# A change to a kernel

A Trainium2 kernel in raw Bass. Each change is traced through the code before it is run; then its result is given, and at the end why.

## The inputs

The reference program's inputs, by name, type and shape:

~~~text
x: float32 [16, 512, 512]
ctx_1024: float32 [16, 512, 512]
mask_Bx1xSxS2_fk1: float32 [16, 1, 512, 512]
L0_xattn_Wq: float32 [512, 1024]
L0_xattn_bq: float32 [1024]
L0_xattn_Wk: float32 [512, 1024]
L0_xattn_bk: float32 [1024]
L0_xattn_Wv: float32 [512, 1024]
L0_xattn_bv: float32 [1024]
L0_xattn_Wo: float32 [1024, 512]
L0_xattn_bo: float32 [512]
L0_xattn_gamma: float32 [512]
L0_xattn_beta: float32 [512]
~~~

## The kernel

This version passes the check below.

~~~python
from contextlib import ExitStack
import concourse.bass as bass
from concourse import mybir
F32 = mybir.dt.float32
F32R = mybir.dt.float32r
ALU = mybir.AluOpType
ACT = mybir.ActivationFunctionType
P = 128
B, S, D = 16, 512, 512
H, DH = 16, 64
GROUPS = 2
GH = H // GROUPS
GW = GH * DH
PAIRS = GH // 2
QT, KT, DT = S // P, S // P, D // P
SCORE_SCALE = 1.0 / 8.0
LN_EPS = 1e-05
RAW_SLOTS = 4
NX = QT + KT
NSTAGED = NX + KT
DMA = 16
SCORE_BANKS, PT_BANKS, FREE_STAGES = 2, 2, 2
CTX_BANKS = 1
FILL_SCHEDULE = [
    (0, 1, "K", 2), (0, 3, "B", 0), (0, 4, "B", 1), (0, 5, "B", 2), (0, 6, "B", 3),
    (1, 1, "Q", 2),
    (2, 0, "K", 3), (2, 2, "Q", 3),
    (3, 0, "X", 0), (3, 1, "X", 1), (3, 2, "X", 2), (3, 3, "X", 3),
    (3, 4, "X", 4), (3, 5, "X", 5), (3, 6, "X", 6), (3, 7, "X", 7),
    (4, 1, "K", 0), (4, 4, "A", 0), (4, 6, "A", 1),
    (5, 0, "Q", 0), (5, 2, "A", 2), (5, 4, "A", 3),
    (6, 0, "K", 1), (6, 2, "Q", 1),
    (7, 4, "V", 0), (7, 5, "V", 1), (7, 6, "V", 2), (7, 7, "V", 3),
]
FILL_BANKS = 3
FILL_BANK = {(kind, k): n % FILL_BANKS for n, (_, _, kind, k) in enumerate(FILL_SCHEDULE)}
def is_ahead(kind, k):
    return kind in "XV" or (kind in "KQ" and k < 2)
def fills(slot, step, first, last):
    for s, t, kind, k in FILL_SCHEDULE:
        if (s, t) != (slot, step):
            continue
        if (kind == "B" and first) or (is_ahead(kind, k) and last):
            continue
        yield kind, k
def cross_attention(nc, x, c, mask, wq, bq, wk, bk, wv, bv, wo, bo, gamma, beta, out):
    ctx = ExitStack()
    with ctx:
        def sb(name, shape, dt=F32):
            return ctx.enter_context(nc.sbuf_tensor(name, shape, dt))
        def ps(name, shape):
            return ctx.enter_context(nc.psum_tensor(name, shape, F32))
        def sem(name):
            return ctx.enter_context(nc.semaphore(name))
        partial = nc.dram_tensor("partial", (B, S, D), F32, kind="Internal").ap()
        w_hi = {w: sb(f"w{w}_hi", [P, DT, GW], F32R) for w in "qkv"}
        w_lo = {w: sb(f"w{w}_lo", [P, DT, GW], F32R) for w in "qkv"}
        w_hi["o"] = sb("wo_hi", [P, PAIRS, D], F32R)
        w_lo["o"] = sb("wo_lo", [P, PAIRS, D], F32R)
        xT = {t: (sb(f"{t}T_hi", [P, DT, S], F32R), sb(f"{t}T_lo", [P, DT, S], F32R)) for t in "cx"}
        q_stack = sb("q_stack", [P, 2, 2, S], F32R)
        k_twice = sb("k_twice", [P, 2, 2, 2, S], F32R)
        v_sb = sb("v_sb", [P, KT, 2 * GW], F32R)
        mask_sb = sb("mask_sb", [P, QT, S])
        acc = sb("acc", [P, QT, D])
        raw = sb("raw", [P, RAW_SLOTS, D])
        stage = sb("stage", [P, 2, S])
        probs = sb("probs", [P, 2, QT, S])
        pT_hi = sb("pT_hi", [P, KT, S], F32R)
        pT_lo = sb("pT_lo", [P, KT, S], F32R)
        ctxT_hi = sb("ctxT_hi", [P, 2, S], F32R)
        ctxT_lo = sb("ctxT_lo", [P, 2, S], F32R)
        ctxT = sb("ctxT", [P, S])
        gamma_b, beta_b, bo_b = sb("gamma_b", [P, D]), sb("beta_b", [P, D]), sb("bo_b", [P, D])
        ident = sb("ident", [P, P])
        bias_col = {n: sb(f"b{n}_col", [P, GROUPS * PAIRS]) for n in "qkv"}
        row_max, neg_max = sb("row_max", [P, 2, QT]), sb("neg_max", [P, 2, QT])
        row_sum, inv_sum = sb("row_sum", [P, 2, QT]), sb("inv_sum", [P, 2, QT])
        stats, moments = sb("stats", [P, QT, 6]), sb("moments", [P, QT, 2])
        eps4, half4 = sb("eps4", [P, QT]), sb("half4", [P, QT])
        var_eps, rstd = sb("var_eps", [P, QT]), sb("rstd", [P, QT])
        score_ps = ps("score_ps", [P, SCORE_BANKS, S])
        pT_ps = ps("pT_ps", [P, PT_BANKS, S])
        ctx_ps = ps("ctx_ps", [P, S])
        fill_ps = ps("fill_ps", [P, FILL_BANKS, S])
        consts_in = sem("consts_in")
        consts_set = sem("consts_set")
        w_in = {w: sem(f"w_in_{w}") for w in "qkvo"}
        w_hi_done = sem("w_hi_done")
        w_split = sem("w_split")
        raw_in = [sem(f"raw_in{r}") for r in range(RAW_SLOTS)]
        mask_in = [sem(f"mask_in{q}") for q in range(QT)]
        acc_in = [sem(f"acc_in{q}") for q in range(QT)]
        stored = [sem(f"stored{q}") for q in range(QT)]
        x_ready = sem("x_ready")
        v_ready = sem("v_ready")
        staged = sem("staged")
        stage_hi = sem("stage_hi")
        stage_split = sem("stage_split")
        qk_ready = sem("qk_ready")
        qk_hi = sem("qk_hi")
        qk_lo = sem("qk_lo")
        k_dup = [[sem(f"k_dup{i}{a}") for a in "ab"] for i in range(2)]
        s_ready = sem("s_ready")
        masked = sem("masked")
        max_negated = sem("max_negated")
        exp_done = sem("exp_done")
        sum_inverted = sem("sum_inverted")
        p_ready = sem("p_ready")
        t_ready = sem("t_ready")
        pT_hi_done = sem("pT_hi_done")
        pT_split = sem("pT_split")
        pv_ready = sem("pv_ready")
        ctx_crossed = sem("ctx_crossed")
        ctx_added = sem("ctx_added")
        ctx_hi_done = sem("ctx_hi_done")
        ctx_split = sem("ctx_split")
        out_ready = sem("out_ready")
        acc_added = sem("acc_added")
        bo_added = sem("bo_added")
        stats_done = sem("stats_done")
        moments_done = sem("moments_done")
        eps_added = sem("eps_added")
        rstd_done = sem("rstd_done")
        centered = sem("centered")
        normed = sem("normed")
        waits_passed = sem("waits_passed")
        def staged_no(n, kind, k):
            return n * NSTAGED + (k if kind == "X" else NX + k) + 1
        def qk_no(n, kind, p):
            return n * 2 * PAIRS + 2 * p + (kind == "Q") + 1
        def out_no(n, kind, q):
            return n * 2 * QT + (q if kind == "A" else QT + q) + 1
        def fill_read(n, kind, k):
            if kind in "XV":
                return staged, staged_no(n, kind, k)
            if kind in "KQ":
                return qk_lo, qk_no(n, kind, k)
            return acc_added, out_no(n, kind, k)
        def batch_of(it, kind, k):
            if kind == "B":
                return it - 1
            return it + 1 if is_ahead(kind, k) else it
        def batches(eng, prologue, body, epilogue):
            for g in range(GROUPS):
                prologue(g)
                body(g, 0, True, False)
                with eng.Fori(1, B - 1) as b:
                    body(g, b, False, False)
                body(g, B - 1, False, True)
                epilogue(g)
        def wait_alone(eng, semaphore, value):
            eng.wait_ge(semaphore, value)
            if not isinstance(value, int):
                eng.sem_inc(waits_passed, 1)
        def head_at(it, h, last):
            if h < GH:
                return it, h
            return (None, None) if last else (it + 1, h - GH)
        def v_part(tile, lo):
            view = v_sb[:, tile, :].rearrange("p (j a e) -> p j a e", a=4, e=DH)
            return view[:, :, 1:3, :] if lo else view[:, :, 0:4:3, :]
        block = ctx.enter_context(nc.Block())
        @block.sync
        def _(sp):
            for n, vec in (("q", bq), ("k", bk), ("v", bv)):
                with nc.allow_non_contiguous_dma(reason="once, 1024 values to columns"):
                    sp.dma_start(bias_col[n][:, :], vec.rearrange("(j p) -> p j", p=P)).then_inc(consts_in, DMA)
            for dst, vec in ((gamma_b, gamma), (beta_b, beta), (bo_b, bo)):
                sp.dma_start(dst[:, :], vec.partition_broadcast(P)).then_inc(consts_in, DMA)
            def load_raw(n, b, j):
                if isinstance(n, int) and n * NX + j < RAW_SLOTS:
                    pass
                else:
                    sp.wait_ge(x_ready, n * NX + j - RAW_SLOTS + 1)
                src, t = (c, j) if j < KT else (x, j - KT)
                sp.dma_start(raw[:, j % RAW_SLOTS, :], src[b, t * P:(t + 1) * P, :]).then_inc(
                    raw_in[j % RAW_SLOTS], DMA)
            def load_mask(n, b, q):
                if not (isinstance(n, int) and n == 0):
                    sp.wait_ge(masked, (n * GH - 1) * QT + q + 1 + SCORE_BANKS)
                sp.dma_start(mask_sb[:, q, :], mask[b, 0, q * P:(q + 1) * P, :]).then_inc(mask_in[q], DMA)
            def load_acc(g, it, b, q):
                if not (isinstance(it, int) and it == 0):
                    sp.wait_ge(stored[q], it * DMA)
                src = (x, partial)[g]
                sp.dma_start(acc[:, q, :], src[b, q * P:(q + 1) * P, :]).then_inc(acc_in[q], DMA)
            def store(g, it, b, q):
                if g == 0:
                    sp.wait_ge(acc_added, out_no(it, "B", q))
                else:
                    sp.wait_ge(normed, (it - B) * QT + q + 1)
                dst = (partial, out)[g]
                sp.dma_start(dst[b, q * P:(q + 1) * P, :], acc[:, q, :]).then_inc(stored[q], DMA)
            def prologue(g):
                if g:
                    sp.wait_ge(out_ready, out_no(g * B - 1, "B", QT - 1))
                cols = slice(g * GW, (g + 1) * GW)
                for i, (w, mat) in enumerate((("q", wq), ("k", wk), ("v", wv), ("o", wo))):
                    if i >= 2:
                        sp.wait_ge(w_split, 4 * g + i - 1)
                    src = mat[cols, :].rearrange("(j p) n -> p j n", p=P) if w == "o" else \
                        mat[:, cols].rearrange("(j p) n -> p j n", p=P)
                    sp.dma_start(probs[:, i % 2, :, :], src).then_inc(w_in[w], DMA)
                    if i < 2:
                        for j in range(4 * i, 4 * i + 4):
                            if i == 0:
                                load_raw(g * B, 0, j)
                for j in range(RAW_SLOTS, NX):
                    load_raw(g * B, 0, j)
                for q in range(QT):
                    load_mask(g * B, 0, q)
            def body(g, b, first, last):
                it = b + g * B
                if not last:
                    for j in range(RAW_SLOTS):
                        load_raw(it + 1, b + 1, j)
                for q in range(QT):
                    if not first:
                        store(g, it - 1, b - 1, q)
                if g == 0:
                    for q in range(QT):
                        load_acc(g, it, b, q)
                if not last:
                    for j in range(RAW_SLOTS, NX):
                        load_raw(it + 1, b + 1, j)
                if g == 1:
                    for q in range(QT):
                        load_acc(g, it, b, q)
                if not last:
                    for q in range(QT):
                        load_mask(it + 1, b + 1, q)
            def epilogue(g):
                for q in range(QT):
                    store(g, g * B + B - 1, B - 1, q)
            batches(sp, prologue, body, epilogue)
            for q in range(QT):
                sp.wait_ge(stored[q], GROUPS * B * DMA)
        @block.tensor
        def _(pe):
            def three_products(bank, lhs, rhs, tiles, more=None):
                todo = [(a, r, t) for t in tiles for a, r in ((0, 0), (1, 0), (0, 1))]
                for n, (a, r, t) in enumerate(todo):
                    mm = nc.tensor.matmul(bank, lhs(a, t), rhs(r, t), start=(n == 0), stop=(n == len(todo) - 1))
                return mm
            def fill(n, kind, k, free):
                if free is not None:
                    pe.wait_ge(*free)
                bank = fill_ps[:, FILL_BANK[kind, k], :]
                if kind == "X":
                    pe.wait_ge(raw_in[k % RAW_SLOTS], (n * (NX // RAW_SLOTS) + k // RAW_SLOTS + 1) * DMA)
                    for t in range(DT):
                        mm = nc.tensor.transpose(bank[:, t * P:(t + 1) * P], raw[:, k % RAW_SLOTS, t * P:(t + 1) * P],
                                                 ident[:, :])
                    mm.then_inc(x_ready, 1)
                elif kind in "KQ":
                    if k == 0:
                        pe.wait_ge(stage_split, staged_no(n, "X", NX - 1 if kind == "Q" else KT - 1) + FREE_STAGES)
                    w = kind.lower()
                    act = xT["x" if kind == "Q" else "c"]
                    three_products(bank, lambda a, t: (w_hi, w_lo)[a][w][:, t, k * P:(k + 1) * P],
                                   lambda r, t: act[r][:, t, :], range(DT)).then_inc(qk_ready, 1)
                elif kind == "V":
                    three_products(bank, lambda a, t: xT["c"][a][:, t, k * P:(k + 1) * P],
                                   lambda r, t: (w_hi, w_lo)[r]["v"][:, t, :], range(DT)).then_inc(v_ready, 1)
                else:
                    pair0 = 0 if kind == "A" else 2
                    if k == 0:
                        pe.wait_ge(ctx_split, n * PAIRS + pair0 + 2)
                    three_products(bank, lambda a, t: (ctxT_hi, ctxT_lo)[a][:, t % 2, k * P:(k + 1) * P],
                                   lambda r, t: (w_hi, w_lo)[r]["o"][:, t, :], (pair0, pair0 + 1)).then_inc(out_ready, 1)
            def scores(n, h, q):
                par, ab = (h // 2) % 2, h % 2
                if q == 0:
                    pe.wait_ge(qk_lo, qk_no(n, "Q", h // 2))
                    pe.wait_ge(k_dup[par][ab], (n * 2 + h // 4 + 1) * DMA)
                pe.wait_ge(masked, (n * GH + h) * QT + q + 1)
                bank = score_ps[:, q % SCORE_BANKS, :]
                qs = q_stack[:, par, ab, q * P:(q + 1) * P]
                nc.tensor.matmul(bank, qs, k_twice[:, par, ab, 0, :], start=True, stop=False)
                nc.tensor.matmul(bank, qs, k_twice[:, par, ab, 1, :], start=False, stop=True).then_inc(s_ready, 1)
            def transposes(it, h, t):
                if t == 0:
                    pe.wait_ge(p_ready, (it * GH + h + 1) * QT)
                pe.wait_ge(pT_split, (it * GH + h) * KT + t + 1)
                for q in range(QT):
                    mm = nc.tensor.transpose(pT_ps[:, t % PT_BANKS, q * P:(q + 1) * P],
                                             probs[:, h % 2, q, t * P:(t + 1) * P], ident[:, :])
                mm.then_inc(t_ready, 1)
            def values(it, h, t):
                if h == 0 and t == 0:
                    pe.wait_ge(stage_split, staged_no(it, "V", KT - 1) + FREE_STAGES)
                if t == 0:
                    pe.wait_ge(ctx_added, it * GH + h + 1)
                pe.wait_ge(pT_split, (it * GH + h) * KT + t + 1 + PT_BANKS)
                v = v_sb[:, t, h * P:(h + 1) * P]
                nc.tensor.matmul(ctx_ps[:, :], v, pT_hi[:, t, :], start=(t == 0), stop=False)
                mm = nc.tensor.matmul(ctx_ps[:, :], v, pT_lo[:, t, :], start=False, stop=(t == KT - 1))
                if t == KT - 1:
                    mm.then_inc(pv_ready, 1)
            users = {}
            def prologue(g):
                n = g * B
                if g == 0:
                    pe.wait_ge(consts_set, 4)
                users.clear()
                for kind, k in [("X", j) for j in range(NX)] + [("K", 0), ("Q", 0), ("K", 1), ("Q", 1)] + \
                        [("V", t) for t in range(KT)]:
                    bank = FILL_BANK[kind, k]
                    free = users.get(bank)
                    if free is None and g:
                        free = (acc_added, out_no(n - 1, "B", QT - 1))
                    if (kind, k) == ("K", 0):
                        pe.wait_ge(w_split, 4 * g + 4)
                    fill(n, kind, k, free)
                    users[bank] = fill_read(n, kind, k)
                for h in range(2):
                    for q in range(QT):
                        scores(n, h, q)
            def body(g, b, first, last):
                it = b + g * B
                users.clear()
                users.update((FILL_BANK["V", t], fill_read(it, "V", t)) for t in range(KT))
                for slot in range(GH):
                    for step in range(8):
                        if step < 4:
                            transposes(it, slot, step)
                        else:
                            values(it, slot, step - 4)
                            n, h = head_at(it, slot + 2, last)
                            if n is not None:
                                scores(n, h, step - 4)
                        for kind, k in fills(slot, step, first, last):
                            n = batch_of(it, kind, k)
                            bank = FILL_BANK[kind, k]
                            fill(n, kind, k, users[bank])
                            users[bank] = fill_read(n, kind, k)
            def epilogue(g):
                it = g * B + B - 1
                for q in range(QT):
                    bank = FILL_BANK["B", q]
                    fill(it, "B", q, users[bank])
                    users[bank] = fill_read(it, "B", q)
            batches(pe, prologue, body, epilogue)
        @block.scalar
        def _(act):
            def evacuate(n, kind, k):
                bank = fill_ps[:, FILL_BANK[kind, k], :]
                if kind in "XV":
                    i = staged_no(n, kind, k)
                    act.wait_ge(*((x_ready, n * NX + k + 1) if kind == "X" else (v_ready, n * KT + k + 1)))
                    act.wait_ge(stage_split, i)
                    slot = (k if kind == "X" else NX + k) % 2
                    nc.scalar.activation(stage[:, slot, :], bank, ACT.Copy).then_inc(staged, 1)
                elif kind in "KQ":
                    act.wait_ge(qk_ready, qk_no(n, kind, k))
                    for ab, part in ((0, slice(0, DH)), (1, slice(DH, P))):
                        dst = k_twice[part, k % 2, ab, 0, :] if kind == "K" else q_stack[part, k % 2, ab, :]
                        last = nc.scalar.activation(dst, bank[part, :], ACT.Identity,
                                                    bias=bias_of(kind, n, k)[part, :])
                    last.then_inc(qk_hi, 1)
            group = [0]
            def bias_of(kind, n, k):
                col = group[0] * PAIRS + k
                return bias_col[kind.lower()][:, col:col + 1]
            def duplicate_keys(n, p):
                act.wait_ge(qk_lo, qk_no(n, "K", p))
                for ab, (a, z) in ((0, (slice(0, DH), slice(DH, P))), (1, (slice(DH, P), slice(0, DH)))):
                    act.dma_start(k_twice[z, p % 2, ab, :, :].bitcast(F32),
                                  k_twice[a, p % 2, ab, :, :].bitcast(F32)).then_inc(k_dup[p % 2][ab], DMA)
            def exponentials(n, h, half):
                act.wait_ge(max_negated, (n * GH + h) * 2 + half + 1)
                for q in (2 * half, 2 * half + 1):
                    nc.scalar.activation(probs[:, h % 2, q, :], probs[:, h % 2, q, :], ACT.Exp,
                                         bias=neg_max[:, h % 2, q:q + 1],
                                         accum_out=row_sum[:, h % 2, q:q + 1]).then_inc(exp_done, 1)
            def transposed_hi(it, h, t):
                act.wait_ge(t_ready, (it * GH + h) * KT + t + 1)
                nc.scalar.activation(pT_hi[:, t, :], pT_ps[:, t % PT_BANKS, :], ACT.Copy).then_inc(pT_hi_done, 1)
            def cross(it, h):
                act.wait_ge(pv_ready, it * GH + h + 1)
                if h % 2 == 0 and not (isinstance(it, int) and it == 0 and h == 0):
                    act.wait_ge(ctx_split, it * PAIRS + h // 2)
                dst, src = (slice(0, DH), slice(DH, P)) if h % 2 == 0 else (slice(DH, P), slice(0, DH))
                nc.scalar.activation(ctxT[dst, :], ctx_ps[src, :], ACT.Copy).then_inc(ctx_crossed, 1)
            def prologue(g):
                group[0] = g
                if g == 0:
                    act.wait_ge(consts_in, 6 * DMA)
                n = g * B
                for i, w in enumerate("qkvo"):
                    act.wait_ge(w_in[w], (g + 1) * DMA)
                    nc.scalar.activation(w_hi[w][:, :, :], probs[:, i % 2, :, :], ACT.Copy).then_inc(w_hi_done, 1)
                for j in range(NX):
                    evacuate(n, "X", j)
                for p in range(2):
                    evacuate(n, "K", p)
                    duplicate_keys(n, p)
                    evacuate(n, "Q", p)
                for t in range(KT):
                    evacuate(n, "V", t)
                exponentials(n, 0, 0)
                exponentials(n, 0, 1)
                exponentials(n, 1, 0)
            def body(g, b, first, last):
                it = b + g * B
                for slot in range(GH):
                    for step in range(8):
                        if step < 4:
                            transposed_hi(it, slot, step)
                        if step == 0 and slot > 0:
                            cross(it, slot - 1)
                        for at, ahead, half in ((1, 1, 1), (7, 2, 0)):
                            n, h = head_at(it, slot + ahead, last)
                            if step == at and n is not None:
                                exponentials(n, h, half)
                        for kind, k in fills(slot, step, first, last):
                            evacuate(batch_of(it, kind, k), kind, k)
                            if kind == "K":
                                duplicate_keys(batch_of(it, kind, k), k)
                cross(it, GH - 1)
            batches(act, prologue, body, lambda g: None)
        @block.vector
        def _(dve):
            nc.vector.sem_inc(masked, SCORE_BANKS)
            nc.vector.sem_inc(pT_split, PT_BANKS)
            nc.vector.sem_inc(ctx_added, CTX_BANKS)
            group = [0]
            def mask_and_max(n, h, q):
                if h == 0:
                    dve.wait_ge(mask_in[q], (n + 1) * DMA)
                wait_alone(dve, s_ready, (n * GH + h) * QT + q + 1)
                nc.vector.tensor_tensor_reduce(
                    out=probs[:, h % 2, q, :], in0=score_ps[:, q % SCORE_BANKS, :], in1=mask_sb[:, q, :],
                    scale=SCORE_SCALE, scalar=-3.0e38, op0=ALU.mult, op1=ALU.max,
                    accum_out=row_max[:, h % 2, q:q + 1]).then_inc(masked, 1)
            def invert_sums(n, h, half):
                dve.wait_ge(exp_done, (n * GH + h) * QT + 2 * half + 2)
                cols = slice(2 * half, 2 * half + 2)
                nc.vector.reciprocal(inv_sum[:, h % 2, cols], row_sum[:, h % 2, cols]).then_inc(sum_inverted, 1)
            def transposed_lo(it, h, t):
                dve.wait_ge(pT_hi_done, (it * GH + h) * KT + t + 1)
                nc.vector.tensor_tensor(pT_lo[:, t, :], pT_ps[:, t % PT_BANKS, :], pT_hi[:, t, :],
                                        ALU.subtract).then_inc(pT_split, 1)
            def add_context(it, h):
                dve.wait_ge(ctx_crossed, it * GH + h + 1)
                part = slice(0, DH) if h % 2 == 0 else slice(DH, P)
                col = group[0] * PAIRS + h // 2
                nc.vector.scalar_tensor_tensor(
                    out=ctxT[part, :], in0=ctx_ps[part, :], scalar=bias_col["v"][part, col:col + 1],
                    in1=ctxT[part, :], op0=ALU.add, op1=ALU.add).then_inc(ctx_added, 1)
            def evacuate(n, kind, k):
                bank = fill_ps[:, FILL_BANK[kind, k], :]
                if kind in "KQ":
                    dve.wait_ge(qk_hi, qk_no(n, kind, k))
                    col = group[0] * PAIRS + k
                    for ab, part, other in ((0, slice(0, DH), slice(DH, P)), (1, slice(DH, P), slice(0, DH))):
                        hi = k_twice[part, k % 2, ab, 0, :] if kind == "K" else q_stack[part, k % 2, ab, :]
                        lo = k_twice[part, k % 2, ab, 1, :] if kind == "K" else q_stack[other, k % 2, ab, :]
                        last = nc.vector.scalar_tensor_tensor(
                            out=lo, in0=bank[part, :], scalar=bias_col[kind.lower()][part, col:col + 1], in1=hi,
                            op0=ALU.add, op1=ALU.subtract)
                    last.then_inc(qk_lo, 1)
                elif kind in "AB":
                    dve.wait_ge(out_ready, out_no(n, kind, k))
                    if kind == "A":
                        dve.wait_ge(acc_in[k], (n + 1) * DMA)
                        if group[0] == 0:
                            dve.wait_ge(bo_added, n * QT + k + 1)
                    else:
                        dve.wait_ge(acc_added, out_no(n, "A", k))
                    nc.vector.tensor_tensor(acc[:, k, :], bank, acc[:, k, :], ALU.add).then_inc(acc_added, 1)
            def layer_norm(it, slot, step):
                n = it - B
                if slot == 1 and step < 4:
                    dve.wait_ge(acc_added, out_no(it, "B", step))
                    nc.vector.bn_stats(stats[:, step, :], acc[:, step, :]).then_inc(stats_done, 1)
                elif slot == 1:
                    q = step - 4
                    wait_alone(dve, stats_done, n * QT + q + 1)
                    nc.vector.bn_aggr(moments[:, q, :], stats[:, q, :]).then_inc(moments_done, 1)
                elif slot == 2 and step < 4:
                    dve.wait_ge(moments_done, (n + 1) * QT)
                    nc.vector.scalar_tensor_tensor(
                        out=acc[:, step, :], in0=acc[:, step, :], scalar=moments[:, step, 0:1], in1=gamma_b[:, :],
                        op0=ALU.subtract, op1=ALU.mult).then_inc(centered, 1)
                elif slot == 2:
                    q = step - 4
                    dve.wait_ge(rstd_done, n + 1)
                    dve.wait_ge(centered, n * QT + q + 1)
                    nc.vector.scalar_tensor_tensor(
                        out=acc[:, q, :], in0=acc[:, q, :], scalar=rstd[:, q:q + 1], in1=beta_b[:, :],
                        op0=ALU.mult, op1=ALU.add).then_inc(normed, 1)
            def prologue(g):
                group[0] = g
                if g == 0:
                    dve.wait_ge(consts_in, 6 * DMA)
                n = g * B
                for i, w in enumerate("qkvo"):
                    dve.wait_ge(w_hi_done, 4 * g + i + 1)
                    nc.vector.tensor_tensor(w_lo[w][:, :, :], probs[:, i % 2, :, :], w_hi[w][:, :, :],
                                            ALU.subtract).then_inc(w_split, 1)
                for p in range(2):
                    evacuate(n, "K", p)
                    evacuate(n, "Q", p)
                for h in range(2):
                    for q in range(QT):
                        mask_and_max(n, h, q)
                    if h == 0:
                        invert_sums(n, 0, 0)
                        invert_sums(n, 0, 1)
            def body(g, b, first, last):
                it = b + g * B
                for slot in range(GH):
                    for step in range(8):
                        if step < 4:
                            transposed_lo(it, slot, step)
                        elif head_at(it, slot + 2, last)[0] is not None:
                            mask_and_max(*head_at(it, slot + 2, last), step - 4)
                        if step == 1 and slot > 0:
                            add_context(it, slot - 1)
                        n, h = head_at(it, slot + 1, last)
                        if n is not None and step in (1, 3):
                            invert_sums(n, h, (step - 1) // 2)
                        for kind, k in fills(slot, step, first, last):
                            evacuate(batch_of(it, kind, k), kind, k)
                        if g == 1 and not first and slot in (1, 2):
                            layer_norm(it - 1, slot, step)
                add_context(it, GH - 1)
            def epilogue(g):
                it = g * B + B - 1
                for q in range(QT):
                    evacuate(it, "B", q)
                if g == 1:
                    for slot in (1, 2):
                        for step in range(8):
                            layer_norm(it, slot, step)
            batches(dve, prologue, body, epilogue)
        @block.gpsimd
        def _(pool):
            nc.gpsimd.sem_inc(stage_split, FREE_STAGES)
            nc.gpsimd.memset(ident[:, :], 0.0).then_inc(consts_set, 1)
            nc.gpsimd.memset(eps4[:, :], LN_EPS).then_inc(consts_set, 1)
            nc.gpsimd.memset(half4[:, :], -0.5).then_inc(consts_set, 1)
            pool.wait_ge(consts_set, 3)
            nc.gpsimd.affine_select(out=ident[:, :], in_=ident[:, :], compare_op=ALU.not_equal, fill=1.0, base=0,
                                    pattern=[[-1, P]], channel_multiplier=1).then_inc(consts_set, 1)
            def split_staged(n, kind, k):
                i = staged_no(n, kind, k)
                wait_alone(pool, staged, i)
                if kind == "X":
                    hi, lo = (z[:, :, (k % KT) * P:(k % KT + 1) * P] for z in xT["c" if k < KT else "x"])
                    src = stage[:, k % 2, :].rearrange("p (t s) -> p t s", t=DT)
                else:
                    hi, lo = v_part(k, False), v_part(k, True)
                    src = stage[:, (NX + k) % 2, :].rearrange("p (j a e) -> p j a e", a=2, e=DH)
                nc.gpsimd.tensor_scalar(hi, src, 1.0, 1.0, ALU.mult, ALU.mult).then_inc(stage_hi, 1)
                pool.wait_ge(stage_hi, i)
                nc.gpsimd.tensor_tensor(lo, src, hi, ALU.subtract).then_inc(stage_split, 1)
            def negate_max(n, h, half):
                wait_alone(pool, masked, (n * GH + h) * QT + 2 * half + 2 + SCORE_BANKS)
                cols = slice(2 * half, 2 * half + 2)
                nc.gpsimd.tensor_scalar(neg_max[:, h % 2, cols], row_max[:, h % 2, cols], -1.0, 1.0, ALU.mult,
                                        ALU.mult).then_inc(max_negated, 1)
            def normalize(n, h, half):
                wait_alone(pool, sum_inverted, (n * GH + h) * 2 + half + 1)
                for q in (2 * half, 2 * half + 1):
                    nc.gpsimd.tensor_scalar(probs[:, h % 2, q, :], probs[:, h % 2, q, :], inv_sum[:, h % 2, q:q + 1],
                                            1.0, ALU.mult, ALU.mult).then_inc(p_ready, 1)
            def split_context(it, p):
                i = it * PAIRS + p + 1
                wait_alone(pool, ctx_added, it * GH + 2 * p + 2 + CTX_BANKS)
                nc.gpsimd.tensor_scalar(ctxT_hi[:, p % 2, :], ctxT[:, :], 1.0, 1.0, ALU.mult,
                                        ALU.mult).then_inc(ctx_hi_done, 1)
                pool.wait_ge(ctx_hi_done, i)
                nc.gpsimd.tensor_tensor(ctxT_lo[:, p % 2, :], ctxT[:, :], ctxT_hi[:, p % 2, :],
                                        ALU.subtract).then_inc(ctx_split, 1)
            def add_bo(it, q):
                pool.wait_ge(acc_in[q], (it + 1) * DMA)
                nc.gpsimd.tensor_tensor(acc[:, q, :], acc[:, q, :], bo_b[:, :], ALU.add).then_inc(bo_added, 1)
            def inverse_deviation(it):
                n = it - B
                pool.wait_ge(moments_done, (n + 1) * QT)
                nc.gpsimd.tensor_tensor(var_eps[:, :], moments[:, :, 1], eps4[:, :], ALU.add).then_inc(eps_added, 1)
                pool.wait_ge(eps_added, n + 1)
                nc.gpsimd.tensor_tensor(rstd[:, :], var_eps[:, :], half4[:, :], ALU.pow).then_inc(rstd_done, 1)
            def prologue(g):
                if g == 0:
                    pool.wait_ge(consts_in, 6 * DMA)
                n = g * B
                for j in range(NX):
                    split_staged(n, "X", j)
                for t in range(KT):
                    split_staged(n, "V", t)
                for half in range(2):
                    negate_max(n, 0, half)
                for half in range(2):
                    normalize(n, 0, half)
                negate_max(n, 1, 0)
            def body(g, b, first, last):
                it = b + g * B
                for slot in range(GH):
                    for step in range(8):
                        for at, ahead, work, half in ((0, 1, negate_max, 1), (2, 1, normalize, 0),
                                                      (4, 1, normalize, 1), (6, 2, negate_max, 0)):
                            n, h = head_at(it, slot + ahead, last)
                            if step == at and n is not None:
                                work(n, h, half)
                        if step == 2 and slot in (2, 4, 6):
                            split_context(it, slot // 2 - 1)
                        if g == 0 and slot == 3 and step < 4:
                            add_bo(it, step)
                        if g == 1 and not first and slot == 2 and step == 0:
                            inverse_deviation(it - 1)
                        for kind, k in fills(slot, step, first, last):
                            if kind in "XV":
                                split_staged(batch_of(it, kind, k), kind, k)
                split_context(it, PAIRS - 1)
            def epilogue(g):
                if g == 1:
                    inverse_deviation(g * B + B - 1)
            batches(pool, prologue, body, epilogue)
_INS = ['x', 'ctx_1024', 'mask_Bx1xSxS2_fk1', 'L0_xattn_Wq', 'L0_xattn_bq', 'L0_xattn_Wk', 'L0_xattn_bk',
        'L0_xattn_Wv', 'L0_xattn_bv', 'L0_xattn_Wo', 'L0_xattn_bo', 'L0_xattn_gamma', 'L0_xattn_beta']
def kernel(**inputs):
    import numpy as _np
    import concourse.bacc as _bacc
    from concourse import mybir as _mybir
    from concourse.bass_utils import run_bass_kernel_spmd as _run
    nc = _bacc.Bacc("TRN2", target_bir_lowering=False, num_devices=1, dynamic_dma_scratch_size=1024)
    arrays, args = {}, []
    for name in _INS:
        a = _np.ascontiguousarray(inputs[name])
        arrays[f"in_{name}"] = a
        args.append(nc.dram_tensor(f"in_{name}", a.shape, _mybir.dt.from_np(a.dtype), kind="ExternalInput").ap())
    args.append(nc.dram_tensor("out_0", (B, S, D), F32, kind="ExternalOutput").ap())
    cross_attention(nc, *args)
    r = _run(nc, [arrays], core_ids=[0])
    return r.results[0]["out_0"]
~~~

## The check

Each version is built for the chip and then run in the instruction-level simulator with its race detector on. The run must end, and the outputs must be finite and agree with the reference within bounds. A version can fail by a data race, a semaphore race, a deadlock, NaN or inf, wrong values, a read of memory that it has not written, or a refusal by the build. The simulator fills memory that was never written with NaN and refuses most reads of bytes that still belong to an earlier tile.

## Change 1, to the kernel above

~~~diff
--- before.py
+++ after.py
@@ -21,28 +21,34 @@
 DMA = 16
 SCORE_BANKS, PT_BANKS, FREE_STAGES = 2, 2, 2
 CTX_BANKS = 1
-FILL_SCHEDULE = [
-    (0, 1, "K", 2), (0, 3, "B", 0), (0, 4, "B", 1), (0, 5, "B", 2), (0, 6, "B", 3),
-    (1, 1, "Q", 2),
-    (2, 0, "K", 3), (2, 2, "Q", 3),
-    (3, 0, "X", 0), (3, 1, "X", 1), (3, 2, "X", 2), (3, 3, "X", 3),
-    (3, 4, "X", 4), (3, 5, "X", 5), (3, 6, "X", 6), (3, 7, "X", 7),
-    (4, 1, "K", 0), (4, 4, "A", 0), (4, 6, "A", 1),
-    (5, 0, "Q", 0), (5, 2, "A", 2), (5, 4, "A", 3),
-    (6, 0, "K", 1), (6, 2, "Q", 1),
-    (7, 4, "V", 0), (7, 5, "V", 1), (7, 6, "V", 2), (7, 7, "V", 3),
+SLOT_FILLS = [
+    [("K", 2), ("Q", 2)],
+    [("B", q) for q in range(QT)],
+    [("K", 3), ("Q", 3)],
+    [("X", j) for j in range(NX)],
+    [("K", 0), ("Q", 0)],
+    [("A", q) for q in range(QT)],
+    [("K", 1), ("Q", 1)],
+    [("V", t) for t in range(KT)],
 ]
 FILL_BANKS = 3
-FILL_BANK = {(kind, k): n % FILL_BANKS for n, (_, _, kind, k) in enumerate(FILL_SCHEDULE)}
+FILL_BANK = {fill: n % FILL_BANKS for n, fill in enumerate(f for slot in SLOT_FILLS for f in slot)}
+FILL_PARTS = {"K": DT, "Q": DT, "V": DT, "A": 2, "B": 2, "X": 1}
+PARTS_PER_STEP = {8: (1, 2, 2, 2, 1, 0, 0, 0), 16: (0, 0, 0, 0, 4, 4, 4, 4)}
+def part_table():
+    table = {}
+    for slot, todo in enumerate(SLOT_FILLS):
+        parts = [(kind, k, part) for kind, k in todo for part in range(FILL_PARTS[kind])]
+        for step, count in enumerate(PARTS_PER_STEP[len(parts)]):
+            table[slot, step], parts = parts[:count], parts[count:]
+    return table
+PARTS = part_table()
 def is_ahead(kind, k):
     return kind in "XV" or (kind in "KQ" and k < 2)
+def parts_of(slot, step, first, last):
+    return [p for p in PARTS[slot, step] if not (p[0] == "B" and first) and not (is_ahead(p[0], p[1]) and last)]
 def fills(slot, step, first, last):
-    for s, t, kind, k in FILL_SCHEDULE:
-        if (s, t) != (slot, step):
-            continue
-        if (kind == "B" and first) or (is_ahead(kind, k) and last):
-            continue
-        yield kind, k
+    return [(kind, k) for kind, k, part in parts_of(slot, step, first, last) if part == FILL_PARTS[kind] - 1]
 def cross_attention(nc, x, c, mask, wq, bq, wk, bk, wv, bv, wo, bo, gamma, beta, out):
     ctx = ExitStack()
     with ctx:
@@ -238,13 +244,13 @@
                 sp.wait_ge(stored[q], GROUPS * B * DMA)
         @block.tensor
         def _(pe):
-            def three_products(bank, lhs, rhs, tiles, more=None):
-                todo = [(a, r, t) for t in tiles for a, r in ((0, 0), (1, 0), (0, 1))]
-                for n, (a, r, t) in enumerate(todo):
-                    mm = nc.tensor.matmul(bank, lhs(a, t), rhs(r, t), start=(n == 0), stop=(n == len(todo) - 1))
-                return mm
-            def fill(n, kind, k, free):
-                if free is not None:
+            def three_products(bank, lhs, rhs, tile, is_first, is_last):
+                nc.tensor.matmul(bank, lhs(0, tile), rhs(0, tile), start=is_first, stop=False)
+                nc.tensor.matmul(bank, lhs(1, tile), rhs(0, tile), start=False, stop=False)
+                return nc.tensor.matmul(bank, lhs(0, tile), rhs(1, tile), start=False, stop=is_last)
+            def fill(n, kind, k, part, free):
+                is_first, is_last = part == 0, part == FILL_PARTS[kind] - 1
+                if is_first and free is not None:
                     pe.wait_ge(*free)
                 bank = fill_ps[:, FILL_BANK[kind, k], :]
                 if kind == "X":
@@ -254,21 +260,27 @@
                                                  ident[:, :])
                     mm.then_inc(x_ready, 1)
                 elif kind in "KQ":
-                    if k == 0:
+                    if k == 0 and is_first:
                         pe.wait_ge(stage_split, staged_no(n, "X", NX - 1 if kind == "Q" else KT - 1) + FREE_STAGES)
                     w = kind.lower()
                     act = xT["x" if kind == "Q" else "c"]
-                    three_products(bank, lambda a, t: (w_hi, w_lo)[a][w][:, t, k * P:(k + 1) * P],
-                                   lambda r, t: act[r][:, t, :], range(DT)).then_inc(qk_ready, 1)
+                    mm = three_products(bank, lambda a, t: (w_hi, w_lo)[a][w][:, t, k * P:(k + 1) * P],
+                                        lambda r, t: act[r][:, t, :], part, is_first, is_last)
+                    if is_last:
+                        mm.then_inc(qk_ready, 1)
                 elif kind == "V":
-                    three_products(bank, lambda a, t: xT["c"][a][:, t, k * P:(k + 1) * P],
-                                   lambda r, t: (w_hi, w_lo)[r]["v"][:, t, :], range(DT)).then_inc(v_ready, 1)
+                    mm = three_products(bank, lambda a, t: xT["c"][a][:, t, k * P:(k + 1) * P],
+                                        lambda r, t: (w_hi, w_lo)[r]["v"][:, t, :], part, is_first, is_last)
+                    if is_last:
+                        mm.then_inc(v_ready, 1)
                 else:
-                    pair0 = 0 if kind == "A" else 2
+                    pair = part if kind == "A" else 2 + part
                     if k == 0:
-                        pe.wait_ge(ctx_split, n * PAIRS + pair0 + 2)
-                    three_products(bank, lambda a, t: (ctxT_hi, ctxT_lo)[a][:, t % 2, k * P:(k + 1) * P],
-                                   lambda r, t: (w_hi, w_lo)[r]["o"][:, t, :], (pair0, pair0 + 1)).then_inc(out_ready, 1)
+                        pe.wait_ge(ctx_split, n * PAIRS + pair + 1)
+                    mm = three_products(bank, lambda a, t: (ctxT_hi, ctxT_lo)[a][:, t % 2, k * P:(k + 1) * P],
+                                        lambda r, t: (w_hi, w_lo)[r]["o"][:, t, :], pair, is_first, is_last)
+                    if is_last:
+                        mm.then_inc(out_ready, 1)
             def scores(n, h, q):
                 par, ab = (h // 2) % 2, h % 2
                 if q == 0:
@@ -312,7 +324,8 @@
                         free = (acc_added, out_no(n - 1, "B", QT - 1))
                     if (kind, k) == ("K", 0):
                         pe.wait_ge(w_split, 4 * g + 4)
-                    fill(n, kind, k, free)
+                    for part in range(FILL_PARTS[kind]):
+                        fill(n, kind, k, part, free)
                     users[bank] = fill_read(n, kind, k)
                 for h in range(2):
                     for q in range(QT):
@@ -330,16 +343,18 @@
                             n, h = head_at(it, slot + 2, last)
                             if n is not None:
                                 scores(n, h, step - 4)
-                        for kind, k in fills(slot, step, first, last):
+                        for kind, k, part in parts_of(slot, step, first, last):
                             n = batch_of(it, kind, k)
                             bank = FILL_BANK[kind, k]
-                            fill(n, kind, k, users[bank])
-                            users[bank] = fill_read(n, kind, k)
+                            fill(n, kind, k, part, users[bank])
+                            if part == FILL_PARTS[kind] - 1:
+                                users[bank] = fill_read(n, kind, k)
             def epilogue(g):
                 it = g * B + B - 1
                 for q in range(QT):
                     bank = FILL_BANK["B", q]
-                    fill(it, "B", q, users[bank])
+                    for part in range(FILL_PARTS["B"]):
+                        fill(it, "B", q, part, users[bank])
                     users[bank] = fill_read(it, "B", q)
             batches(pe, prologue, body, epilogue)
         @block.scalar
@@ -472,19 +487,19 @@
                     nc.vector.tensor_tensor(acc[:, k, :], bank, acc[:, k, :], ALU.add).then_inc(acc_added, 1)
             def layer_norm(it, slot, step):
                 n = it - B
-                if slot == 1 and step < 4:
+                if slot == 2 and step < 4:
                     dve.wait_ge(acc_added, out_no(it, "B", step))
                     nc.vector.bn_stats(stats[:, step, :], acc[:, step, :]).then_inc(stats_done, 1)
-                elif slot == 1:
+                elif slot == 2:
                     q = step - 4
                     wait_alone(dve, stats_done, n * QT + q + 1)
                     nc.vector.bn_aggr(moments[:, q, :], stats[:, q, :]).then_inc(moments_done, 1)
-                elif slot == 2 and step < 4:
+                elif slot == 3 and step < 4:
                     dve.wait_ge(moments_done, (n + 1) * QT)
                     nc.vector.scalar_tensor_tensor(
                         out=acc[:, step, :], in0=acc[:, step, :], scalar=moments[:, step, 0:1], in1=gamma_b[:, :],
                         op0=ALU.subtract, op1=ALU.mult).then_inc(centered, 1)
-                elif slot == 2:
+                elif slot == 3:
                     q = step - 4
                     dve.wait_ge(rstd_done, n + 1)
                     dve.wait_ge(centered, n * QT + q + 1)
@@ -524,7 +539,7 @@
                             invert_sums(n, h, (step - 1) // 2)
                         for kind, k in fills(slot, step, first, last):
                             evacuate(batch_of(it, kind, k), kind, k)
-                        if g == 1 and not first and slot in (1, 2):
+                        if g == 1 and not first and slot in (2, 3):
                             layer_norm(it - 1, slot, step)
                 add_context(it, GH - 1)
             def epilogue(g):
@@ -532,7 +547,7 @@
                 for q in range(QT):
                     evacuate(it, "B", q)
                 if g == 1:
-                    for slot in (1, 2):
+                    for slot in (2, 3):
                         for step in range(8):
                             layer_norm(it, slot, step)
             batches(dve, prologue, body, epilogue)
@@ -610,7 +625,7 @@
                             split_context(it, slot // 2 - 1)
                         if g == 0 and slot == 3 and step < 4:
                             add_bo(it, step)
-                        if g == 1 and not first and slot == 2 and step == 0:
+                        if g == 1 and not first and slot == 3 and step == 0:
                             inverse_deviation(it - 1)
                         for kind, k in fills(slot, step, first, last):
                             if kind in "XV":
~~~

### Trace

1. Hunks in order.
- The schedule becomes `SLOT_FILLS`, with `FILL_PARTS`, `PARTS_PER_STEP`, `part_table`, `parts_of` and a new `fills`. This alters `FILL_BANK` and the step of every fill.
- `three_products` and `fill` take one part. They touch `fill_ps`, `qk_ready`, `v_ready`, `out_ready`, and the waits on `stage_split` and `ctx_split`.
- The tensor prologue, body and epilogue loop over parts, and `users` is updated at the last part.
- `layer_norm` moves from slots 1, 2 to slots 2, 3 (`stats`, `moments`, `acc`, `normed`), in body and epilogue.
- Pool's `inverse_deviation` moves from slot 2 to slot 3, step 0.
- The sync block is not changed.

2. The tables. Part counts per slot are 8, 8, 8, 8, 8, 8, 8, 16, and both keys exist. An 8-part slot spreads as 1, 2, 2, 2, 1 over steps 0 to 4. So slot 0 runs K2 part 0; K2 parts 1, 2; K2 part 3 and Q2 part 0; Q2 parts 1, 2; Q2 part 3. Slot 3 runs X0; X1, X2; X3, X4; X5, X6; X7. Slot 7 runs one whole V per step 4 to 7. No part is left over.

3. Banks. The enumeration gives K2 0, Q2 1, B0..B3 2, 0, 1, 2, K3 0, Q3 1, X0..X7 2, 0, 1, 2, 0, 1, 2, 0, K0 1, Q0 2, A0..A3 0, 1, 2, 0, K1 1, Q1 2, V0..V3 0, 1, 2, 0. Can a second group open in a bank while the first is still partial? Each fill's parts are consecutive among fills, and scores, transposes and values use other PSUM tensors, so no `start` falls inside another group. `users` is read at part 0 and replaced at the last part. The body seeds it from V, where bank 0 ends as V3, the last writer. This closes on `if is_first and free is not None`.

4. Counters. The order K2, Q2, K3, Q3, then K0, Q0, K1, Q1 of the next batch matches `qk_no`. A(it) in slot 5, then B(it) in slot 1 of the next trip, matches `out_no`. `then_inc` fires only under `is_last`, once per fill. The consumers' `fills` lists exactly those last parts, in the same order.

5. Does K2 overwrite keys still in use? It replaces parity 0, last read by scores of head 1, issued in slot 7 of the preceding trip. ACT writes only after `qk_ready`, attached to a later matmul; the Trainium skill's TensorE page says matmuls complete in program order. K3 ends at slot 2 step 2, after head 3's scores in slot 1. K0 ends in slot 4, after head 5's in slot 3. K1 ends in slot 6, after head 7's in slot 5. Head 4's scores at slot 2 step 4 need Q2, issued by slot 0 step 4. No hazard appears.

6. `ctxT_hi` and `ctxT_lo`. A part 0 waits `n * PAIRS + 1`, part 1 waits `+ 2`; B waits `+ 3` and `+ 4`. Each is the split of the pair it reads. Can Pool overwrite while A3 reads? `split_context(it, 2)` waits for head 5's `ctx_added`, which follows `values(it, 5, 3)` at slot 5 step 7, later than A3 at step 4. B3 ends at slot 1 step 4, and `split_context(it, 0)` needs head 1's values, which end at slot 1 step 7. Both are ordered.

7. `xT` and `v_sb`. Q3 finishes reading `xT` at slot 2 step 4, and the first X of the next batch is transposed in slot 3, so the Pool split comes after. V tile t is produced after `values(it, 7, t)` in the same step. Closed by `wait_alone(pool, staged, i)`.

8. Group 0 on the sync queue. For it=1 the queue is: raw 0..3 of batch 2, stores of batch 0 waiting on `acc_added` of B, acc loads, raw 4..7, masks. B is added in DVE's slot 1, before any X in slot 3. PE's X4 waits raw slot 0 a second time; its load waits `x_ready` for X0 at slot 3 step 0. That progresses. `add_bo` at slot 3 gets its acc loads too.

9. Group 1 on the same queue. Here `store` waits `normed, (it - B) * QT + q + 1`, and body order is raw 0..3, then all four stores, then raw 4..7. Where is `normed` now produced? In `layer_norm` at slot 3, steps 4 to 7. Take it=17 (b=1, neither first nor last). `store(1, 16, 0, q)` waits `normed` >= 1, 2, 3, 4. All must pass before `load_raw(18, 2, 4)` is issued.

10. PE in it=17, slot 3, step 2 issues X3 and X4 for n=18. X4 waits `raw_in[0]` >= (18*2 + 1 + 1)*16 = 608. Loads so far into raw slot 0 are two per batch for batches 0 to 17, and j=0 of batch 18: 37 loads, 592. The missing 16 come from `load_raw(18, 2, 4)`, behind the stores. PE's stream halts there, before `transposes(17, 3, 3)` at step 3.

11. Can DVE reach slot 3 step 4 without that transpose? At slot 3 step 3 it runs `transposed_lo(17, 3, 3)`, which waits `pT_hi_done` >= (17*8+3)*4+4 = 560. ACT's `transposed_hi` waits `t_ready` >= 560, and that increment is attached to `transposes(17, 3, 3)`. DVE therefore stops at step 3 with `normed` at 0: the first `normed` is at step 4 and the one for q=3 at step 7. The cycle is PE X4 → `raw_in[0]` → SP store → `normed` → DVE step 3 → `pT_hi_done` → `t_ready` → PE. Nothing else increments `normed` or `raw_in[0]`.

12. Does an escape exist through the first trip? At it=16 `first` is true, so no stores are queued and X proceeds. The loop body with b=1 is the first trip that has both stores and X fills. The old order had `normed` complete at slot 2 step 7, before any X in slot 3; the move of `layer_norm` to slot 3, with X4 at step 2, closes the ring.

13. Remaining places. `inverse_deviation` at Pool slot 3 step 0 waits `moments_done`, produced by DVE in slot 2, so it adds no cycle. Packed X fills at two per step: ACT's X3 needs the split of X1, which Pool performs in step 1, so staging advances. Operands, shapes and memory sizes do not change.

14. Weighing: group 0 shows no race and no wrong count, so it should finish. Group 1 is forecast to stop at it=17 on every schedule, since each edge of the ring is program order on one queue or a semaphore with a single producer. The expected first failure is a deadlock.

Verdict before the run: it deadlocks (chance of passing: 3 in 100).

### Result

The version deadlocked.

~~~text
DeadlockException: Deadlock detected!
simulate(): machine quiescent with 24 timeline(s) still parked — deadlock:
  core 0 I-10051: parked on SemWait { wait: SyncWait { sync_type: semaphore, id: 158, ant_name: Some("normed"), wait_mode: sem_ge_reg, wait_value: None, wait_reg: Some("SP_tmp_379") }, receive_overhead_ns: 0 }
  core 0 I-3950: parked on SemWait { wait: SyncWait { sync_type: semaphore, id: 108, ant_name: Some("raw_in0"), wait_mode: sem_ge_reg, wait_value: None, wait_reg: Some("PE_tmp_3947") }, receive_overhead_ns: 29 }
  core 0 I-6303: parked on SemWait { wait: SyncWait { sync_type: semaphore, id: 124, ant_name: Some("x_ready"), wait_mode: sem_ge_reg, wait_value: None, wait_reg: Some("Activation_tmp_6299") }, receive_overhead_ns: 4 }
[cut]
~~~

## Trying a fix

Steps 9 to 11 found it: SP parks on `normed` in `store`, PE on `raw_in0` at X4, Activation on `x_ready`. The message is cut before any DVE line. Repair: group 1's raw loads 4..7 must precede its stores. Moving `layer_norm` back would have `bn_stats` await its own later B add.

~~~diff
--- before.py
+++ after.py
@@ -223,5 +223,5 @@
                         load_raw(it + 1, b + 1, j)
                 for q in range(QT):
-                    if not first:
+                    if g == 0 and not first:
                         store(g, it - 1, b - 1, q)
                 if g == 0:
@@ -232,4 +232,7 @@
                         load_raw(it + 1, b + 1, j)
                 if g == 1:
+                    for q in range(QT):
+                        if not first:
+                            store(g, it - 1, b - 1, q)
                     for q in range(QT):
                         load_acc(g, it, b, q)
~~~

Raw loads 4..7 now wait only for X0..X3, so X4 gets its 608 and DVE reaches `normed` in slot 3. Stores and acc loads follow, in time for A in slot 5; the masks serve slot 6. Each `load_acc` still waits for `stored[q]`, and no count changes. Group 0 keeps its order, which `add_bo` in slot 3 needs. The remaining risk is a race or a wrong value in group 1 that the deadlock hid. Chance of passing: 88 in 100.

The patched version passed the check.

The check passed, so group 1 now ends and no race or wrong value showed behind the deadlock; the patched version was not run on a chip. The patch cures the fault and keeps the whole of change 1. It gives up only the issue of group 1's stores ahead of raw 4..7.

"must precede its stores" is too strong: store 0 needs only the first `normed`, at step 4, so raw 7 could follow it. "which `add_bo` in slot 3 needs" is false: X3 waits for X0's `staged`, not for its split, so raw 4..7 could come before group 0's acc loads too.

## Why change 1 failed

The rule, from the code, is that a wait on a queue blocks everything behind it, including loads that another engine needs before the wait can be met. Before the change, `normed` was complete at slot 2, step 7, ahead of every X in slot 3, so the stores could safely stand in front of raw 4..7.

A chip would hang too: the debugging page of the Trainium skill names unsatisfiable semaphore waits as a cause of hangs.

The trace in hindsight. Steps 9 to 11 decided it, and their numbers hold on recounting. Step 1 is wrong that the change alters "the step of every fill": X0, X1 and V0 to V3 keep their slots and steps. The forecast does not rest on that sentence. "Nothing else increments `normed` or `raw_in[0]`" holds for this ring: the 37 earlier `raw_in[0]` loads are already counted, and the loads after `load_raw(18, 2, 4)` come later on the same queue. ACT is parked on `x_ready`, one step before the `t_ready` wait that step 11 lists, and that wait leads to PE as well.

To carry over. When a producer is moved to a later slot, find the queue that waits for it and list what stands behind that wait. Then check whether the producer, or any engine that it waits for, needs something from that list before the producer's new place can be reached, in the first trip where both occur.
